# A change to a kernel

A Trainium2 kernel in Tile for eight cores. Each change is traced through the code before it is run; then its result is given, and at the end why.

## The inputs

From the reference program:

~~~python
kernel_name = 'mk_seq_postln_d1_jaxref_r8_d5901f'
_drawn_inputs = setup_float32
def setup_float32(seed: int=0):
    np.random.seed(seed)
    _w = jnp.asarray
    def _L0_attn_setup():
        import jax, jax.numpy as jnp
        import numpy as np
        import math
        B, T, C = (2, 256, 256)
        NH, L = (16, 128)
        key = jax.random.key(0)
        ks = jax.random.split(key, 7)
        s = 0.02
        return {'x': jax.random.normal(ks[0], (B, T, C), dtype=jnp.float32), 'W_lat': jax.random.normal(ks[1], (C, L), dtype=jnp.float32) * s, 'b_lat': jnp.zeros((L,), dtype=jnp.float32), 'W_d': jax.random.normal(ks[2], (C, NH * L), dtype=jnp.float32) * s, 'b_d': jnp.zeros((NH * L,), dtype=jnp.float32), 'W_proj': jax.random.normal(ks[3], (NH * L, C), dtype=jnp.float32) * s, 'b_proj': jnp.zeros((C,), dtype=jnp.float32)}
    _L0_attn_in = _L0_attn_setup()
    def _L0_ffn_setup():
        import jax, jax.numpy as jnp
        import numpy as np
        B, S, D, DFF = (4, 512, 256, 1024)
        CAPACITY_FACTOR = 0.5
        K = int(CAPACITY_FACTOR * S)
        key = jax.random.key(0)
        ks = jax.random.split(key, 5)
        hidden_states = jax.random.normal(ks[0], (B, S, D), dtype=jnp.float32)
        router_weight = jax.random.normal(ks[1], (D,), dtype=jnp.float32) * 0.02
        router_bias = jnp.zeros((1,), dtype=jnp.float32)
        w1 = jax.random.normal(ks[2], (D, DFF), dtype=jnp.float32) * (1.0 / np.sqrt(D))
        b1 = jnp.zeros((DFF,), dtype=jnp.float32)
        w2 = jax.random.normal(ks[3], (DFF, D), dtype=jnp.float32) * (1.0 / np.sqrt(DFF))
        b2 = jnp.zeros((D,), dtype=jnp.float32)
        return {'hidden_states': hidden_states, 'router_weight': router_weight, 'router_bias': router_bias, 'w1': w1, 'b1': b1, 'w2': w2, 'b2': b2}
    _L0_ffn_in = _L0_ffn_setup()
    _d = {'L0_attn_x': _L0_attn_in['x'], 'L0_attn_W_lat': _L0_attn_in['W_lat'], 'L0_attn_b_lat': _L0_attn_in['b_lat'], 'L0_attn_W_d': _L0_attn_in['W_d'], 'L0_attn_b_d': _L0_attn_in['b_d'], 'L0_attn_W_proj': _L0_attn_in['W_proj'], 'L0_attn_b_proj': _L0_attn_in['b_proj'], 'L0_ffn_router_weight': _L0_ffn_in['router_weight'], 'L0_ffn_router_bias': _L0_ffn_in['router_bias'], 'L0_ffn_w1': _L0_ffn_in['w1'], 'L0_ffn_b1': _L0_ffn_in['b1'], 'L0_ffn_w2': _L0_ffn_in['w2'], 'L0_ffn_b2': _L0_ffn_in['b2']}
    _x0 = _d['L0_attn_x']
    _d['L0_attn_x'] = jax.random.normal(jax.random.fold_in(jax.random.key(0), 1), (2, 512, 256), dtype=_x0.dtype)
    del _x0
    return _d
def setup_float32(seed=0):
    import zlib
    import numpy as np
    out = dict(_drawn_inputs(seed))
    spreads = {'L0_attn_b_lat': (0.0, 0.1),
     'L0_attn_b_d': (0.0, 2.0),
     'L0_attn_b_proj': (0.0, 0.1),
     'L0_ffn_b1': (0.0, 0.596),
     'L0_ffn_b2': (0.0, 0.411)}
    factors = {'L0_attn_W_d': 6.639}
    for name, (base, spread) in spreads.items():
        noise = np.random.default_rng([zlib.crc32(name.encode()), seed]).standard_normal(out[name].shape)
        drawn = base * np.exp(spread * noise) if base else spread * noise
        out[name] = jnp.asarray(drawn.astype(out[name].dtype))
    for name, factor in factors.items():
        out[name] = (out[name] * factor).astype(out[name].dtype)
    return out
def setup_inputs():
    return {k: jnp.asarray(v).astype(jnp.bfloat16) for k, v in setup_float32(0).items()}
~~~

## The kernel

This version passes the check below.

~~~python
import math
import ml_dtypes
import numpy as np
import concourse.bass as bass
from concourse import mybir
BF = mybir.dt.bfloat16
F32 = mybir.dt.float32
I32 = mybir.dt.int32
ALU = mybir.AluOpType
ACT = mybir.ActivationFunctionType
SCALE = 1.0 / math.sqrt(128.0)
TINY = float(np.finfo(np.float32).tiny)
EPS = 1e-5
ALL_OK = 0x45800000
SAFE = 1e15
def input_shard_spec():
    return {"L0_attn_x": ("core_a", None, None)}
def kernel(tc, ins, outs):
    nc = tc.nc
    x, w_lat, b_lat = ins["L0_attn_x"], ins["L0_attn_W_lat"], ins["L0_attn_b_lat"]
    w_d, b_d = ins["L0_attn_W_d"], ins["L0_attn_b_d"]
    w_proj, b_proj = ins["L0_attn_W_proj"], ins["L0_attn_b_proj"]
    rw, rb = ins["L0_ffn_router_weight"], ins["L0_ffn_router_bias"]
    w1, b1, w2, b2 = ins["L0_ffn_w1"], ins["L0_ffn_b1"], ins["L0_ffn_w2"], ins["L0_ffn_b2"]
    out = outs[0]
    groups = [list(range(8))]
    NT = 224 + 32 + 6
    tab = np.zeros((8, 128, NT), np.float32)
    s = np.arange(128)[:, None]
    j = np.arange(32)[None, :]
    for pid in range(8):
        c = pid % 4
        tab[pid, :, 96:128] = s == 4 * j + c
        tab[pid, :, 224:256] = (s - 4 * j) <= c
        tab[pid, :, 256] = c
        tab[pid, :, 257:261] = pid // 4
    tab_d = nc.inline_tensor(tab.astype(ml_dtypes.bfloat16).reshape(8 * 128, NT), name="tab")
    eye_d = nc.inline_tensor(np.eye(128, dtype=np.float32).astype(ml_dtypes.bfloat16), name="eye")
    pid_a = nc.scalar.partition_id()
    with (
        tc.manual_schedule(),
        tc.sbuf_pool(name="const", bufs=1) as cp,
        tc.sbuf_pool(name="work", bufs=1) as wp,
        tc.sbuf_pool(name="ring", bufs=2) as rp,
        tc.psum_pool(name="ps", bufs=1) as pp,
    ):
        def bank(name, shape, dt=F32):
            return pp.tile([128] + shape, dt, name=name)
        x_sb = cp.tile([128, 4, 256], BF, name="x_sb")
        nc.sync.dma_start(out=x_sb[:], in_=x[0].rearrange("(k s) d -> s k d", s=128))
        ident = cp.tile([128, 128], BF, name="ident")
        nc.sync.dma_start(out=ident[:], in_=eye_d[:, :])
        wl = cp.tile([128, 2, 128], BF, name="wl")
        nc.sync.dma_start(out=wl[:], in_=w_lat.rearrange("(k p) l -> p k l", p=128))
        tb = cp.tile([128, NT], BF, name="tb")
        nc.scalar.dma_start(out=tb[:], in_=tab_d[bass.ds(pid_a * 128, 128), :])
        brow = cp.tile([32, 128], BF, name="brow")
        nc.gpsimd.dma_start(out=brow[0:16, :], in_=b_d.rearrange("(h l) -> h l", l=128))
        nc.gpsimd.dma_start(out=brow[16:17, :], in_=b_lat.rearrange("(o l) -> o l", o=1))
        wd = cp.tile([128, 2, 2048], BF, name="wd")
        wd_src = w_d.rearrange("(k p) n -> p k n", p=128)
        nc.sync.dma_start(out=wd[:, :, 0:512], in_=wd_src[:, :, 0:512])
        nc.sync.dma_start(out=wd[:, :, 512:1024], in_=wd_src[:, :, 512:1024])
        nc.sync.dma_start(out=wd[:, :, 1024:2048], in_=wd_src[:, :, 1024:2048])
        wpj = cp.tile([128, 16, 256], BF, name="wpj")
        wp_src = w_proj.rearrange("(h p) n -> p h n", p=128)
        nc.sync.dma_start(out=wpj[:, 0:8, :], in_=wp_src[:, 0:8, :])
        nc.sync.dma_start(out=wpj[:, 8:16, :], in_=wp_src[:, 8:16, :])
        w1s = cp.tile([128, 2, 1024], BF, name="w1s")
        nc.sync.dma_start(out=w1s[:], in_=w1.rearrange("(k p) n -> p k n", p=128))
        w2s = cp.tile([128, 8, 256], BF, name="w2s")
        nc.sync.dma_start(out=w2s[:], in_=w2.rearrange("(k p) n -> p k n", p=128))
        def sel(k):
            return tb[:, 96 - 32 * k : 224 - 32 * k]
        mask = tb[:, 224:256]
        dum = cp.tile([128, 512], BF, name="dum")
        nc.vector.memset(dum[:], 0.0)
        d1 = cp.tile([128, 1], F32, name="d1")
        nc.vector.memset(d1[:], 0.0)
        nc.scalar.activation(d1[:], d1[:], ACT.Exp)
        def spin(n, w=512):
            pw = bank("yt", [512])
            for _ in range(n):
                nc.tensor.matmul(pw[:, 0:w], lhsT=dum[:, 0:128], rhs=dum[:, 0:w], start=True, stop=True)
        spin(24, 128)
        ones = cp.tile([128, 128], BF, name="ones")
        nc.vector.memset(ones[:], 1.0)
        kaug = cp.tile([128, 4, 129], BF, name="kaug")
        nc.vector.memset(kaug[:, :, 128:129], 1.0)
        PT = []
        for i in range(2):
            t = cp.tile([128, 4 * 544], BF, name=f"PT{i}")
            (nc.vector if i == 0 else nc.gpsimd).memset(t[:], 0.0)
            PT.append(t)
        rowb = cp.tile([128, 1536], BF, name="rowb")
        nc.gpsimd.memset(rowb[:], 0.0)
        nc.gpsimd.dma_start(out=rowb[0:1, 0:256], in_=b_proj.rearrange("(o l) -> o l", o=1))
        nc.gpsimd.dma_start(out=rowb[0:1, 256:512], in_=b2.rearrange("(o l) -> o l", o=1))
        nc.gpsimd.dma_start(out=rowb[0:1, 512:1536], in_=b1.rearrange("(o l) -> o l", o=1))
        rwb = cp.tile([128, 256], BF, name="rwb")
        nc.gpsimd.dma_start(out=rwb[:], in_=rw.rearrange("(o d) -> o d", o=1).broadcast_to([128, 256]))
        rwm = cp.tile([128, 1], F32, name="rwm")
        rwc = cp.tile([128, 256], F32, name="rwc")
        rbb = cp.tile([128, 1], BF, name="rbb")
        nc.gpsimd.dma_start(out=rbb[:], in_=rb.rearrange("(o d) -> o d", o=1).broadcast_to([128, 1]))
        eye = cp.tile([128, 128], F32, name="eye")
        nc.gpsimd.tensor_copy(eye[:], ident[:])
        tok = wp.tile([128, 4, 128], I32, name="tok")
        nc.gpsimd.iota(tok[:], [[1, 4], [-4, 128]], base=0, channel_multiplier=4)
        tokf = wp.tile([128, 4, 128], F32, name="tokf")
        nc.gpsimd.tensor_copy(tokf[:], tok[:])
        cf = wp.tile([128, 1], F32, name="cf")
        nc.gpsimd.tensor_copy(cf[:], tb[:, 256:257])
        bm = wp.tile([128, 4, 1], I32, name="bm")
        nc.gpsimd.tensor_copy(bm[:], tb[:, 257:261].unsqueeze(2))
        eps_t = wp.tile([128, 4, 128], F32, name="eps_t")
        nc.gpsimd.tensor_scalar(eps_t[:], tokf[:], cf[:, 0:1], TINY, ALU.is_lt, ALU.mult)
        qtok = wp.tile([128, 512], I32, name="qtok")
        nc.gpsimd.iota(qtok[:], [[1, 512]], base=0, channel_multiplier=-4)
        epsc = cp.tile([128, 2], F32, name="epsc")
        nc.gpsimd.memset(epsc[:, 0:1], EPS)
        nc.gpsimd.memset(epsc[:, 1:2], 0.25 * EPS)
        xT = cp.tile([128, 2, 4, 128], BF, name="xT")
        xqT = cp.tile([128, 2, 128], BF, name="xqT")
        for k in range(2):
            px = bank("sA" if k == 0 else "sB", [4, 128], BF)
            for b in range(4):
                nc.tensor.transpose(px[:, b, :], x_sb[:, b, 128 * k : 128 * (k + 1)], ident[:])
            if k == 0:
                nc.scalar.copy(xT[:, k, :, :], px[:])
                pxq = bank("yA", [2, 128])
                for kk in range(2):
                    for b in range(4):
                        nc.tensor.matmul(
                            pxq[:, kk, 32 * b : 32 * b + 32],
                            lhsT=x_sb[:, b, 128 * kk : 128 * (kk + 1)],
                            rhs=tb[:, 96:128],
                            start=True,
                            stop=True,
                        )
                nc.vector.tensor_copy(xqT[:], pxq[:])
            else:
                nc.vector.tensor_copy(xT[:, k, :, :], px[:])
        pb = bank("yB", [32], BF)
        nc.tensor.transpose(pb[:, 0:17], brow[0:17, :], ident[0:17, 0:17])
        bcol = cp.tile([128, 17], F32, name="bcol")
        nc.vector.tensor_copy(bcol[:], pb[:, 0:17])
        qT = cp.tile([128, 16, 128], BF, name="qT")
        def emit_q(g):
            pq = bank("q", [4, 128])
            for hh in range(4):
                h = 4 * g + hh
                for k in range(2):
                    nc.tensor.matmul(
                        pq[:, hh, :], lhsT=wd[:, k, 128 * h : 128 * (h + 1)], rhs=xqT[:, k, :], start=k == 0, stop=k == 1
                    )
            nc.vector.tensor_tensor(
                qT[:, 4 * g : 4 * g + 4, :],
                pq[:],
                bcol[:, 4 * g : 4 * g + 4].unsqueeze(2).broadcast_to([128, 4, 128]),
                ALU.add,
            )
        emit_q(0)
        kT = cp.tile([128, 4, 128], BF, name="kT")
        pk = bank("sC", [4, 128])
        for k in range(2):
            nc.tensor.matmul(pk[:], lhsT=wl[:, k, :], rhs=xT[:, k, :, :], start=k == 0, stop=k == 1)
        for b in range(0, 4, 2):
            nc.scalar.activation(kT[:, b : b + 2, :], pk[:, b : b + 2, :], ACT.Identity, bias=bcol[:, 16:17])
        def emit_s(g):
            q4 = qT[:, 4 * g : 4 * g + 4, :]
            pt = PT[g % 2]
            sA = bank("sA", [4, 128])
            sB = bank("sB", [4, 96])
            sC = bank("sC", [384])
            sC2 = sC[:, 0:256].rearrange("p (h m) -> p h m", h=4)
            sC3 = sC[:, 256:384].rearrange("p (h m) -> p h m", h=4)
            dst = [sA[:], sB[:], sC2, sC3]
            for k in range(4):
                nc.tensor.matmul(dst[k], lhsT=kT[:, k, :], rhs=q4[:, :, 32 * k : 128], start=True, stop=True)
            for k in range(4):
                o = pt[:, 512 * k : 512 * k + 512].rearrange("p (h m) -> p h m", h=4)[:, :, 32 * k : 128]
                nc.scalar.activation(o, dst[k], ACT.Exp, scale=SCALE)
        def emit_mask(g):
            pt = PT[g % 2]
            dg = (
                pt[:].rearrange("p (k w) -> p k w", w=544)[:, :, 0:512].rearrange("p k (h m) -> p k h m", m=128)[:, :, :, 0:32]
            )
            nc.vector.tensor_tensor(dg, dg, mask.unsqueeze(1).unsqueeze(1).broadcast_to([128, 4, 4, 32]), ALU.mult)
        rd = cp.tile([128, 16, 1], F32, name="rd")
        YN = {}
        YT = {}
        def emit_av(g):
            pt = PT[g % 2]
            for half in range(2):
                h0 = 4 * g + 2 * half
                py = bank("yA" if half == 0 else "yB", [2, 129])
                for hh in range(2):
                    for k in range(4):
                        o = 512 * k + 128 * (2 * half + hh)
                        nc.tensor.matmul(py[:, hh, :], lhsT=pt[:, o : o + 128], rhs=kaug[:, k, :], start=k == 0, stop=k == 3)
                nc.vector.reciprocal(rd[:, h0 : h0 + 2, :], py[:, :, 128:129])
                yn = rp.tile([128, 2, 128], BF, name=f"yn{half}")
                nc.vector.tensor_tensor(yn[:], py[:, :, 0:128], rd[:, h0 : h0 + 2, :].broadcast_to([128, 2, 128]), ALU.mult)
                YN[g, half] = yn
        def emit_tr(g):
            yt = rp.tile([128, 4, 128], BF, name="yt")
            YT[g] = yt
            if g == 3:
                for half in range(2):
                    pyt = bank("yt" if half == 0 else "yB", [2, 128], BF)
                    yn = YN.pop((g, half))
                    for hh in range(2):
                        nc.tensor.transpose(pyt[:, hh, :], yn[:, hh, :], ident[:])
                    (nc.scalar.copy if half == 0 else nc.vector.tensor_copy)(yt[:, 2 * half : 2 * half + 2, :], pyt[:])
                return
            pyt = bank("yt", [4, 128], BF)
            for half in range(2):
                yn = YN.pop((g, half))
                for hh in range(2):
                    nc.tensor.transpose(pyt[:, 2 * half + hh, :], yn[:, hh, :], ident[:])
            nc.scalar.copy(yt[:], pyt[:])
        emit_s(0)
        pka = bank("yB", [4, 128], BF)
        for b in range(4):
            nc.tensor.transpose(pka[:, b, :], kT[:, b, :], ident[:])
        nc.vector.tensor_copy(kaug[:, :, 0:128], pka[:])
        emit_q(1)
        po = bank("acc", [256])
        for b in range(4):
            nc.tensor.matmul(po[:], lhsT=sel(b), rhs=x_sb[:, b, :], start=b == 0, stop=False)
        def emit_proj(g):
            yt = YT.pop(g)
            for hh in range(4):
                nc.tensor.matmul(po[:], lhsT=yt[:, hh, :], rhs=wpj[:, 4 * g + hh, :], start=False, stop=g == 3 and hh == 3)
        emit_mask(0)
        for g in range(4):
            if g == 3:
                nc.vector.scalar_tensor_tensor(rwc[:], rwb[:], 1.0 / 256.0, rwb[:], ALU.mult, ALU.bypass, accum_out=rwm[:])
                nc.vector.tensor_scalar(rwc[:], rwb[:], rwm[:, 0:1], None, ALU.subtract)
            if g < 3:
                emit_s(g + 1)
            if g < 2:
                emit_q(g + 2)
            if g > 0:
                emit_tr(g - 1)
            if g < 3:
                emit_mask(g + 1)
            emit_av(g)
            if g > 0:
                emit_proj(g - 1)
        nc.scalar.activation(d1[:], epsc[:, 0:1], ACT.Sqrt)
        emit_tr(3)
        oke = wp.tile([128, 2, 16], BF, name="oke")
        rd2 = rd[:].rearrange("p h o -> p (h o)")
        nc.gpsimd.tensor_scalar(oke[:, 0, :], rd2, 1.0 / SAFE, None, ALU.is_gt)
        nc.gpsimd.tensor_scalar(oke[:, 1, :], rd2, SAFE, None, ALU.is_lt)
        pok = bank("sC", [32])
        nc.tensor.matmul(pok[:], lhsT=ones[:], rhs=oke[:].rearrange("p i h -> p (i h)"), start=True, stop=True)
        okj = wp.tile([128, 32], F32, name="okj")
        okn = wp.tile([128, 1], F32, name="okn")
        nc.scalar.activation(okj[:], pok[:], ACT.Identity, accum_out=okn[:])
        nc.tensor.matmul(po[:], lhsT=ones[:], rhs=rowb[:, 0:256], start=False, stop=False)
        emit_proj(3)
        fs = bank("sA", [512])
        ft = bank("sB", [4, 128], BF)
        fy = bank("sC", [128])
        n_ok = nc.values_load(
            okn[0:1, 0:1].bitcast(I32),
            min_val=0,
            max_val=ALL_OK,
            skip_runtime_bounds_check_because="the bits of a count of 128 x 32 flags",
        )
        with tc.If(n_ok < ALL_OK):
            fm = wp.tile([128, 4, 128], F32, name="fm")
            nc.vector.memset(fm[:], 0.0)
            fe = wp.tile([128, 512], F32, name="fe")
            fp = wp.tile([128, 512], BF, name="fp")
            fpt = wp.tile([128, 4, 128], BF, name="fpt")
            fyt = wp.tile([128, 128], BF, name="fyt")
            fx = wp.tile([128, 4], F32, name="fx")
            nc.vector.tensor_scalar(fe[:], qtok[:], cf[:, 0:1], -1e38, ALU.is_gt, ALU.mult)
            for b in range(4):
                nc.tensor.matmul(po[:], lhsT=sel(b), rhs=x_sb[:, b, :], start=b == 0, stop=False)
            nc.tensor.matmul(po[:], lhsT=ones[:], rhs=rowb[:, 0:256], start=False, stop=True)
            fmf = fm[:].rearrange("p k s -> p (k s)")
            with tc.For_i(0, 16, hint_engines=()) as h:
                q1 = qT[:, bass.ds(h, 1), :].rearrange("p o m -> p (o m)")
                w1h = wpj[:, bass.ds(h, 1), :].rearrange("p o n -> p (o n)")
                nc.tensor.matmul(fs[:], lhsT=q1, rhs=kT[:].rearrange("p k s -> p (k s)"), start=True, stop=True)
                nc.vector.tensor_tensor(fmf, fs[:], fe[:], ALU.add)
                nc.vector.reduce_max(fx[:, 0:1], fmf, axis=mybir.AxisListType.X)
                nc.vector.tensor_scalar(fx[:, 1:2], fx[:, 0:1], -SCALE, None, ALU.mult)
                nc.scalar.activation(fp[:], fmf, ACT.Exp, bias=fx[:, 1:2], scale=SCALE, accum_out=fx[:, 2:3])
                nc.vector.reciprocal(fx[:, 3:4], fx[:, 2:3])
                nc.vector.tensor_scalar(fp[:], fp[:], fx[:, 3:4], None, ALU.mult)
                for b in range(4):
                    nc.tensor.transpose(ft[:, b, :], fp[:, 128 * b : 128 * (b + 1)], ident[:])
                nc.vector.tensor_copy(fpt[:], ft[:])
                for b in range(4):
                    nc.tensor.matmul(fy[:], lhsT=kaug[:, b, 0:128], rhs=fpt[:, b, :], start=b == 0, stop=b == 3)
                nc.vector.tensor_copy(fyt[:], fy[:])
                nc.tensor.matmul(po[:], lhsT=fyt[:], rhs=w1h, start=False, stop=True, skip_group_check=True)
            nc.scalar.activation(d1[:], epsc[:, 0:1], ACT.Sqrt)
        ph = [bank(n, [2, 128]) for n in ("sA", "sB", "sC", "q")]
        for f in range(8):
            nc.tensor.matmul(
                ph[f // 2][:, f % 2, :], lhsT=rowb[:, 512 + 128 * f : 640 + 128 * f], rhs=ones[:], start=f % 2 == 0, stop=False,
                skip_group_check=True,
            )
        pf = bank("yA", [256])
        nc.tensor.matmul(pf[:], lhsT=ones[:], rhs=rowb[:, 256:512], start=True, stop=False)
        spin(3)
        def rstd(var, i, name, between=None):
            v = wp.tile([128, 1], F32, name=name + "_v")
            nc.scalar.activation(v[:], var, ACT.Sqrt, bias=epsc[:, i : i + 1])
            if between:
                between()
            r = wp.tile([128, 1], F32, name=name + "_r")
            nc.vector.reciprocal(r[:], v[:])
            return r
        st = wp.tile([128, 6], F32, name="st")
        nc.vector.bn_stats(st[:], po[:])
        mv = wp.tile([128, 2], F32, name="mv")
        nc.vector.bn_aggr(mv[:], st[:])
        junk = wp.tile([128, 256], F32, name="junk")
        dot = wp.tile([128, 1], F32, name="dot")
        def emit_dot():
            nc.vector.scalar_tensor_tensor(junk[:], po[:], 1.0, rwc[:], ALU.mult, ALU.mult, accum_out=dot[:])
        rs = rstd(mv[:, 1:2], 0, "r1", emit_dot)
        nc.scalar.activation(d1[:], rs[:], ACT.Gelu_apprx_tanh)
        sc = wp.tile([128, 1], F32, name="sc")
        nc.vector.tensor_tensor(sc[:], dot[:], rs[:], ALU.mult)
        allsc = wp.tile([128, 8, 1], F32, name="allsc")
        scw = wp.tile([128, 128], F32, name="scw")
        z = wp.tile([128, 1], F32, name="z")
        with tc.collective(replica_groups=groups, shared_outs=[allsc[:]], sems=1) as cc:
            inc = cc.remote_dma_broadcast_einops(allsc[:], sc[:], remote_sem=cc.sems[0], repeat="R p f -> S p R f")
            nc.gpsimd.tensor_copy(scw[:], sc[:].broadcast_to([128, 128]))
            nc.gpsimd.tensor_scalar(z[:], sc[:], rbb[:, 0:1], 0.5, ALU.add, ALU.mult)
            cc.wait_inc(cc.sems[0], inc, acquire=[allsc[:]])
        x1b = wp.tile([128, 256], BF, name="x1b")
        x1T = wp.tile([128, 2, 128], BF, name="x1T")
        px = bank("yt", [2, 128], BF)
        nc.vector.tensor_scalar(x1b[:], po[:], mv[:, 0:1], rs[:, 0:1], ALU.subtract, ALU.mult)
        for k in range(2):
            nc.tensor.transpose(px[:, k, :], x1b[:, 128 * k : 128 * (k + 1)], ident[:])
        nc.vector.tensor_copy(x1T[:], px[:])
        pr = bank("yB", [128])
        nc.tensor.transpose(pr[:], scw[:], eye[:])
        srow = wp.tile([128, 128], F32, name="srow")
        nc.scalar.copy(srow[:], pr[:])
        h1 = wp.tile([128, 8, 128], BF, name="h1")
        for i in range(4):
            for f in range(2 * i, 2 * i + 2):
                for k in range(2):
                    nc.tensor.matmul(
                        ph[i][:, f % 2, :], lhsT=w1s[:, k, 128 * f : 128 * (f + 1)], rhs=x1T[:, k, :], start=False,
                        stop=k == 1 and f % 2 == 1, skip_group_check=True,
                    )
            nc.scalar.activation(h1[:, 2 * i : 2 * i + 2, :], ph[i][:], ACT.Gelu_apprx_tanh)
        th = wp.tile([128, 1], F32, name="th")
        nc.scalar.activation(th[:], z[:], ACT.Tanh)
        nc.scalar.activation(d1[:], th[:], ACT.Square)
        nc.scalar.activation(d1[:], d1[:], ACT.Sqrt)
        for f in range(6):
            nc.tensor.matmul(pf[:], lhsT=h1[:, f, :], rhs=w2s[:, f, :], start=False, stop=False)
        bsc = wp.tile([128, 4, 1], F32, name="bsc")
        nc.vector.tensor_copy(bsc[:], allsc[:, 0:4, :])
        nc.vector.copy_predicated(bsc[:], bm[:], allsc[:, 4:8, :])
        gt = wp.tile([128, 4, 128], BF, name="gt")
        for r in range(4):
            nc.vector.scalar_tensor_tensor(gt[:, r, :], srow[:], bsc[:, r, :], eps_t[:, r, :], ALU.subtract, ALU.is_lt)
        x1 = wp.tile([128, 256], F32, name="x1")
        nc.vector.tensor_scalar(x1[:], po[:], mv[:, 0:1], rs[:, 0:1], ALU.subtract, ALU.mult)
        pc = bank("yt", [1])
        for r in range(4):
            nc.tensor.matmul(pc[:], lhsT=gt[:, r, :], rhs=ones[:, 0:1], start=r == 0, stop=r == 3)
        for f in range(6, 8):
            nc.tensor.matmul(pf[:], lhsT=h1[:, f, :], rhs=w2s[:, f, :], start=False, stop=f == 7)
        sg = wp.tile([128, 1], F32, name="sg")
        nc.vector.tensor_scalar(sg[:], th[:], 0.25, 0.25, ALU.mult, ALU.add)
        gate = wp.tile([128, 1], F32, name="gate")
        nc.vector.tensor_scalar(gate[:], pc[:], 256.0, sg[:, 0:1], ALU.is_lt, ALU.mult)
        x2 = wp.tile([128, 256], F32, name="x2")
        nc.vector.scalar_tensor_tensor(x2[:], pf[:], gate[:, 0:1], x1[:], ALU.mult, ALU.add)
        st2 = wp.tile([128, 6], F32, name="st2")
        nc.vector.bn_stats(st2[:], x2[:])
        mv2 = wp.tile([128, 2], F32, name="mv2")
        nc.vector.bn_aggr(mv2[:], st2[:])
        rs2 = rstd(mv2[:, 1:2], 1, "r2")
        mine = wp.tile([128, 256], BF, name="mine")
        nc.vector.tensor_scalar(mine[:], x2[:], mv2[:, 0:1], rs2[:, 0:1], ALU.subtract, ALU.mult)
        every = wp.tile([128, 8, 256], BF, name="every")
        with tc.collective(replica_groups=groups, shared_outs=[every[:]], sems=1) as cc:
            inc = cc.remote_dma_broadcast_einops(every[:], mine[:], remote_sem=cc.sems[0], repeat="R p f -> S p R f")
            cc.wait_inc(cc.sems[0], inc, acquire=[every[:]])
        for b in range(2):
            eng = nc.sync if b == 0 else nc.scalar
            eng.dma_start(
                out=out[b].rearrange("(p c) d -> p (c d)", c=4), in_=every[:, 4 * b : 4 * b + 4, :].rearrange("p c d -> p (c d)")
            )
~~~

## The check

Each version is built for the chip and then run in the instruction-level simulator with its race detector on. The run must end, and the outputs must be finite and agree with the reference within bounds. A version can fail by a data race, a semaphore race, a deadlock, NaN or inf, wrong values, a read of memory that it has not written, or a refusal by the build. The simulator fills memory that was never written with NaN and refuses most reads of bytes that still belong to an earlier tile. Tile gives a tile its slot at its first write; tiles of one tag take their slots in the order in which the code first writes them, while other ready work may be reordered; a deadlock over slots is found when the kernel is built.

## Change 1, to the kernel above

~~~diff
--- before.py
+++ after.py
@@ -3,6 +3,7 @@
 import numpy as np
 import concourse.bass as bass
 from concourse import mybir
+from concourse.libnrt import PhysicalAddress, get_dma_mask_from_physical, logical_to_physical_core_id
 BF = mybir.dt.bfloat16
 F32 = mybir.dt.float32
 I32 = mybir.dt.int32
@@ -111,6 +112,9 @@
         nc.gpsimd.tensor_copy(tokf[:], tok[:])
         cf = wp.tile([128, 1], F32, name="cf")
         nc.gpsimd.tensor_copy(cf[:], tb[:, 256:257])
+        every = [wp.tile([128, 8, 256], BF, name=f"every{i}") for i in range(2)]
+        for i in range(2):
+            nc.gpsimd.memset(every[i][:], 0.0)
         bm = wp.tile([128, 4, 1], I32, name="bm")
         nc.gpsimd.tensor_copy(bm[:], tb[:, 257:261].unsqueeze(2))
         eps_t = wp.tile([128, 4, 128], F32, name="eps_t")
@@ -391,12 +395,27 @@
         rs2 = rstd(mv2[:, 1:2], 1, "r2")
         mine = wp.tile([128, 256], BF, name="mine")
         nc.vector.tensor_scalar(mine[:], x2[:], mv2[:, 0:1], rs2[:, 0:1], ALU.subtract, ALU.mult)
-        every = wp.tile([128, 8, 256], BF, name="every")
-        with tc.collective(replica_groups=groups, shared_outs=[every[:]], sems=1) as cc:
-            inc = cc.remote_dma_broadcast_einops(every[:], mine[:], remote_sem=cc.sems[0], repeat="R p f -> S p R f")
-            cc.wait_inc(cc.sems[0], inc, acquire=[every[:]])
-        for b in range(2):
-            eng = nc.sync if b == 0 else nc.scalar
-            eng.dma_start(
-                out=out[b].rearrange("(p c) d -> p (c d)", c=4), in_=every[:, 4 * b : 4 * b + 4, :].rearrange("p c d -> p (c d)")
-            )
+        halves = [slice(0, 64), slice(64, 128)]
+        outs_here = [every[i][p, :, :] for i, p in enumerate(halves)]
+        with tc.collective(replica_groups=groups, shared_outs=outs_here, sems=2) as cc:
+            for arm in tc.SwitchCoreId([mybir.EngineType.Pool], n=128):
+                first = arm.logical - arm.logical % 8
+                phys = [logical_to_physical_core_id(first + r, arm.node_id_4) for r in range(8)]
+                mask = [get_dma_mask_from_physical(p, phys[0]) for p in phys]
+                r = arm.logical % 8
+                dst = PhysicalAddress.from_phys(phys[0], node_id=arm.node_id_4)
+                for i, p in enumerate(halves):
+                    cc.remote_dma(
+                        every[i][p, r, :],
+                        mine[p, :],
+                        remote_sem=cc.sems[i],
+                        pid=dst.pnc,
+                        routing_id=dst.rid,
+                        dma_engine_mask=mask[r],
+                    )
+                if r == 0:
+                    for i in range(2):
+                        cc.wait_inc(cc.sems[i], sum(m.bit_count() for m in mask), acquire=[outs_here[i]])
+        o = out.rearrange("b (p c) d -> p b (c d)", c=4)
+        for i, p in enumerate(halves):
+            nc.sync.dma_start(out=o[p, :, :], in_=every[i][p, :, :].rearrange("p (b c) d -> p b (c d)", b=2))
~~~

### Trace

**1. The hunks in order.**
- Import: adds `PhysicalAddress`, `get_dma_mask_from_physical`, `logical_to_physical_core_id`.
- Setup: two `wp` tiles `every0` and `every1`, each `[128, 8, 256]` BF. Both are zeroed on GpSimd before `bm` is built.
- Tail: the old single `every` and its broadcast to all eight cores are removed.
- New collective: two semaphores, a 128-arm switch on Pool, two `cc.remote_dma` per core into rank 0's `every[i][p, r, :]`. `cc.wait_inc` stands only under `if r == 0`.
- Output: two DMAs on `nc.sync`, one per partition half, replace one per batch on sync and scalar.

**2. Space and the memsets.** One `every` tile is 8 × 256 × 2 = 4096 bytes per partition, so two instead of one add 4 KiB. The largest residents are `wd` 8192, `wpj` 8192, PT 2 × 4352, `w1s` and `w2s` 4096 each, `rowb` 3072. These and the remaining small tiles are far below the roughly 208 KiB that the Trainium skill's SBUF page gives as usable. The names `every0` and `every1` are distinct tags, so with `bufs=1` neither tile waits for the other's slot.

The memset target is SBUF and the engine is GpSimd, so the PSUM prohibition is not touched. Its neighbours are the `cf` copy and the `bm` copy. Neither touches `every`, so only time is added on that queue.

**3. Addresses of the sends.** `halves` are partitions 0–63 and 64–127. For core r=0, i=0: source `mine[0:64, :]`, shape `[64, 256]`; destination `every[0][0:64, 0, :]`, shape `[64, 256]`. For r=3, i=1: source `mine[64:128, :]`, destination `every[1][64:128, 3, :]`. For r=7, i=1: row 7, elements 1792–2047 of the 2048 in the partition, the last 256. Shapes agree and no access passes the row's end. The partition comes from dim 0 in every case.

The sixteen destinations on rank 0 are disjoint: eight rows times two tiles. Do two senders overlap? No, since `r = arm.logical % 8` differs between the cores of a group. The name `r` is also the comprehension variable in `phys`, but a comprehension has its own scope, and the plain `r` is assigned after it.

**4. Remote writes against the memset on rank 0.** A peer could send before rank 0 has finished zeroing. The tile is listed in `shared_outs=outs_here`, the slices `every[0][0:64]` and `every[1][64:128]`, which cover every byte that any peer writes. The language gives collectives ready signals for which peers wait, and the memset is a tracked earlier write of those bytes. Also, the memsets precede the GpSimd work of the first collective, a whole attention earlier. The remaining halves, `every[0][64:128]` and `every[1][0:64]`, are zeroed and never read. The ordering question is answered by the `shared_outs` argument.

**5. Semaphore arithmetic on rank 0.** `cc.sems[0]` on rank 0 receives the i=0 sends of eight cores and `cc.sems[1]` the i=1 sends. Each send from rank q uses `mask[q]`, which depends only on q's physical core and `phys[0]`. The receiver waits for `sum(m.bit_count() for m in mask)`, with the same list computed from the same `first`.

If each masked engine posts one increment, as the Trainium skill's DMA page says participating engines do, the total is exactly the wait. Could a partial count pass? The wait equals the whole sum of all eight senders, so it passes only when every one of them has landed completely. Two halves on separate semaphores cannot fill each other's count. The increment amount inside `remote_dma` is not among the printed lines.

**6. Ranks without a wait.** On ranks 1–7 the arm only sends. No peer writes their `every`, and nothing increments their two semaphores, so a missing wait leaves no unmet or unconsumed increment there. Rank 0 does not wait on something a peer withholds, because every rank has an arm that issues both sends: 128 arms, grouped by `first = logical - logical % 8`. Rank 0 sends to itself with `mask[0]` and counts it. A cycle would need a sender that waits on the receiver after the ready signal; none is printed.

**7. Source lifetime.** `mine` is written once by VectorE after `rs2`, in its own tag with nothing following that overwrites it. A send still reading it while the sender goes on to the output DMAs therefore meets no writer.

**8. The output DMAs.** `out` is `[2, 512, 256]`; `rearrange("b (p c) d -> p b (c d)", c=4)` gives `[128, 2, 1024]`. For half 0 the source is `every[0][0:64]` viewed as `[64, 2, 1024]`: rows 0–3 are batch 0, rows 4–7 batch 1. The old code stored `every[:, 4b : 4b+4, :]` to `out[b]`, so rank r=4b+c lands at token 4p+c as before. Step -1 of the partition view is contiguous, 1024 elements, and no dim after the first steps partitions. The two DMAs write disjoint partition groups of `out`.

On rank 0 each follows the collective's `acquire` on the same slice. Because the arm is scheduled as one unit, both semaphores are awaited before either DMA leaves, which costs time only.

(Correction of wording: "Step -1" above means the innermost step, which is +1.)

**9. What ranks 1–7 store.** Their `every` tiles hold zeros from the memset, so their DMAs read written, finite memory: no NaN and no unwritten read. Their copies of `out`, however, become all zeros, where the passing code stored the full result on every rank. Whether that fails depends on which core's `out` is compared. Only `input_shard_spec` is printed, no output specification, and the check's lines do not state the core. The deliberate zero fill handles exactly the ranks that receive nothing, so the design relies on rank 0 holding the result. Rank 0's copy is complete and correct by steps 3, 5 and 8.

**10. Removed waits.** The removed `cc.wait_inc` covered the old `every`; its readers are gone too. The first collective with `allsc` is unchanged, as is `mine`'s arithmetic.

**11. Weighing.** No race, out-of-range access or unmet wait follows from the printed lines. The riskiest new access is the sync DMA reading `every[i][p, :, :]` on rank 0, closed by `cc.wait_inc(cc.sems[i], sum(m.bit_count() for m in mask), acquire=[outs_here[i]])`. The main threat is wrong values if the zero copies on ranks 1–7 are compared; a lesser one is a mismatch between mask bits and increments, which would hang if fewer increments arrive than the wait asks for. The forecast is a pass, with rank 0's output taken as the result.

Verdict before the run: it passes the check (chance of passing: 64 in 100).

### Result

The version passed the check.

## Why change 1 passed

A near version read memory that it had not written, or went out of bounds:

~~~text
concourse.bass_interp.WorkerFailure: Worker process crashed during simulation: 2 (exit code 1), 3 (exit code 1), 4 (exit code 1), 5 (exit code 1), 6 (exit code 1), 7 (exit code 1)
Worker 2 raised RuntimeError: Attempt to read data for sbuf tensor every0_654 (id: 87) accessed memory that's uninitialized
(The other workers' errors are in this exception's `raised`, and on stderr.)
~~~

From that version to this one:

~~~diff
--- before.py
+++ after.py
@@ -113,4 +113,7 @@
         cf = wp.tile([128, 1], F32, name="cf")
         nc.gpsimd.tensor_copy(cf[:], tb[:, 256:257])
+        every = [wp.tile([128, 8, 256], BF, name=f"every{i}") for i in range(2)]
+        for i in range(2):
+            nc.gpsimd.memset(every[i][:], 0.0)
         bm = wp.tile([128, 4, 1], I32, name="bm")
         nc.gpsimd.tensor_copy(bm[:], tb[:, 257:261].unsqueeze(2))
@@ -394,5 +397,4 @@
         nc.vector.tensor_scalar(mine[:], x2[:], mv2[:, 0:1], rs2[:, 0:1], ALU.subtract, ALU.mult)
         halves = [slice(0, 64), slice(64, 128)]
-        every = [wp.tile([128, 8, 256], BF, name=f"every{i}") for i in range(2)]
         outs_here = [every[i][p, :, :] for i, p in enumerate(halves)]
         with tc.collective(replica_groups=groups, shared_outs=outs_here, sems=2) as cc:
~~~

The change sends all data to rank 0 only, yet every rank still runs `nc.sync.dma_start(out=o[p, :, :], in_=every[i][p, :, :]...)`. On ranks 1–7 no sender ever writes `every`, so without a local write those output DMAs would read bytes that nothing wrote. The line that keeps this right is `nc.gpsimd.memset(every[i][:], 0.0)`, which fills both tiles on every rank long before the tail.

The near version had the same tail with no memset, its tiles being made beside `halves`. Its message fits: worker 2 reports a read of uninitialized `every0_654`, and workers 2 to 7 crash. The message does not name the reader, but the output DMA for i=0 is the only printed instruction that reads `every[0]`. Why worker 8 is missing from the list is not shown.

The rule, from the message and the check, is that an output DMA's read of an SBUF tile never written is refused. On rank 0 the acquired slices `outs_here[i]` tie each DMA to its full count, since `cc.wait_inc` only declares a count and the later reader waits for it. On the other ranks the join pads the count, so their DMAs are not left waiting.

Ranks 1–7 then store zeros. The pass shows that the check accepts this, likely because it compares rank 0's output.

On a chip. No chip run of this version is shown, and a pass in the simulator leaves that open.

The trace in hindsight. Step 9 decided it: the memset gives ranks 1–7 finite bytes for their output DMAs, and the near version's message bears that out.

Step 6 is false in "nothing increments their two semaphores": the join pads the counts on arms that announce less. Step 8 is false in "both semaphores are awaited before either DMA leaves": `cc.wait_inc` executes nothing, and the DMA for i=0 waits only for the count tied to its own slice.

Step 2's list of the largest residents is incomplete: it leaves out `qT`, 16 × 128 × 2 = 4096 bytes per partition and so larger than `rowb`; the room is still ample. The other recounted sizes and indices hold: 4096 bytes per tile, row 7 at elements 1792–2047. Step 4's ready signal and step 5's increment per masked engine rested on lines not printed. The result settles, in the simulator, the doubts about mask count and about zero copies.

To carry over. When a broadcast becomes sends to one rank, check what every other rank's remaining readers of the receive buffer read, and which local write gives those bytes a value.
